# Attention score maxima reduced per query tile, with finer-grained hand-off between TensorE and VectorE

A Trainium2 kernel in raw Bass, reviewed for correctness before it was run.

## The reference

~~~python
import numpy as np
import jax
import jax.numpy as jnp
def _softmax(x, axis=-1):
    return jax.nn.softmax(x, axis=axis)
def _gelu(x):
    return jax.nn.gelu(x, approximate=True)
def _silu(x):
    return jax.nn.silu(x)
def _sigmoid(x):
    return jax.nn.sigmoid(x)
def _layernorm(x, axis=-1, eps=1e-05):
    m = jnp.mean(x, axis=axis, keepdims=True)
    v = jnp.var(x, axis=axis, keepdims=True)
    return (x - m) / jnp.sqrt(v + eps)
def _scatter_add(tgt, idx, src, axis=0):
    return tgt.at[idx].add(src)
def _segment_sum(src, seg, n):
    return jax.ops.segment_sum(src, seg, n)
kernel_name = 'mk_decoder_postln_d1_seqx_r4_9a6dfa'
def setup_inputs(seed: int=0):
    np.random.seed(seed)
    _w = jnp.asarray
    def _rec_inputs():
        import jax
        import jax.numpy as jnp
        _rk = jax.random.key(seed)
        x = -0.000125 + 0.9999 * jax.random.normal(jax.random.fold_in(_rk, 1), (16, 256, 512), jnp.float32)
        _lenS = 256 - jax.random.randint(jax.random.fold_in(_rk, 7), (16,), 0, max(1, 256 // 4) + 1, jnp.int32)
        _lenS2 = 256 - jax.random.randint(jax.random.fold_in(_rk, 8), (16,), 0, max(1, 256 // 4) + 1, jnp.int32)
        _ctx_2048P = jax.random.normal(jax.random.fold_in(_rk, 11), (16, 16, 512), jnp.float32)
        _ctx_2048c = jax.random.dirichlet(jax.random.fold_in(_rk, 511), 0.3 * jnp.ones((16,), jnp.float32), (16, 256))
        _ctx_2048t = jnp.einsum('bsk,bkd->bsd', _ctx_2048c, _ctx_2048P)
        _ctx_2048t = _ctx_2048t * jax.lax.rsqrt(jnp.mean(jnp.square(_ctx_2048t)) + 1e-12) * 0.953939
        ctx_2048 = -1.52775e-05 + 0.999936 * (_ctx_2048t + 0.3 * jax.random.normal(jax.random.fold_in(_rk, 611), (16, 256, 512), jnp.float32))
        return (x, ctx_2048)
    x, ctx_2048 = _rec_inputs()
    def _L0_attn_setup():
        import jax, jax.numpy as jnp
        import numpy as np
        DIM = 512
        HEADS = 16
        HEAD_DIM = DIM // HEADS
        RANK = 16
        ALPHA = 8.0
        SCALING = ALPHA / RANK
        SCALE = HEAD_DIM ** (-0.5)
        def lora_linear(x, W, b, Bm, Am):
            out = jnp.einsum('bld,od->blo', x, W) + b
            upd = jnp.einsum('blr,or->blo', jnp.einsum('bld,rd->blr', x, Bm), Am)
            return out + SCALING * upd
        def _split(t):
            B, L, D = t.shape
            return t.reshape(B, L, HEADS, HEAD_DIM).transpose(0, 2, 1, 3)
        key = jax.random.key(seed)
        ks = jax.random.split(key, 20)
        B, L = (4, 512)
        x = jax.random.normal(ks[0], (B, L, DIM), dtype=jnp.float32)
        s = 0.02
        inp = {'x': x}
        for i, name in enumerate(['q', 'k', 'v', 'o']):
            inp[f'W{name}'] = jax.random.normal(ks[1 + 4 * i], (DIM, DIM), jnp.float32) * s
            inp[f'b{name}'] = jax.random.normal(ks[2 + 4 * i], (DIM,), jnp.float32) * s
            inp[f'B{name}'] = jax.random.normal(ks[3 + 4 * i], (RANK, DIM), jnp.float32) * s
            inp[f'A{name}'] = jax.random.uniform(ks[4 + 4 * i], (DIM, RANK), jnp.float32, -0.1, 0.1)
        return inp
    _L0_attn_all = _L0_attn_setup()
    _L0_attn_in = {k: v for k, v in _L0_attn_all.items() if k in ('Wq', 'bq', 'Bq', 'Aq', 'Wk', 'bk', 'Bk', 'Ak', 'Wv', 'bv', 'Bv', 'Av', 'Wo', 'bo', 'Bo', 'Ao')}
    del _L0_attn_all
    def _L0_xattn_setup():
        import jax, jax.numpy as jnp
        import numpy as np
        NUM_HEADS = 16
        key = jax.random.key(seed)
        k1, k2, k3 = jax.random.split(key, 3)
        B, S, D = (4, 1024, 512)
        q = jax.random.normal(k1, (B, S, D), dtype=jnp.float32)
        k = jax.random.normal(k2, (B, S, D), dtype=jnp.float32)
        v = jax.random.normal(k3, (B, S, D), dtype=jnp.float32)
        decay = jnp.full((1, NUM_HEADS, 1), 0.9, dtype=jnp.float32)
        return {'q': q, 'k': k, 'v': v, 'decay': decay}
    _L0_xattn_all = _L0_xattn_setup()
    _L0_xattn_in = {k: v for k, v in _L0_xattn_all.items() if k in ('decay',)}
    del _L0_xattn_all
    def _L0_ffn_setup():
        import jax, jax.numpy as jnp
        import numpy as np
        EPS = 1e-05
        def rms_norm(x):
            return x * jax.lax.rsqrt(jnp.mean(x * x, axis=-1, keepdims=True) + EPS)
        def act_quant(x):
            scale = 127.0 / jnp.clip(jnp.max(jnp.abs(x), axis=-1, keepdims=True), 1e-05)
            q = jnp.clip(jnp.round(x * scale), -128.0, 127.0) / scale
            return x + jax.lax.stop_gradient(q - x)
        def weight_quant(w):
            scale = 1.0 / jnp.clip(jnp.mean(jnp.abs(w)), 1e-05)
            q = jnp.clip(jnp.round(w * scale), -1.0, 1.0) / scale
            return w + jax.lax.stop_gradient(q - w)
        def bitlinear158(x, w, b):
            xq = act_quant(rms_norm(x))
            wq = weight_quant(w)
            return jnp.einsum('bsd,od->bso', xq, wq) + b
        def layer_norm(x, g, b):
            mu = jnp.mean(x, axis=-1, keepdims=True)
            var = jnp.mean((x - mu) ** 2, axis=-1, keepdims=True)
            return (x - mu) * jax.lax.rsqrt(var + EPS) * g + b
        key = jax.random.key(seed)
        ks = jax.random.split(key, 3)
        d, inner = (512, 2048)
        x = jax.random.normal(ks[0], (4, 512, d), dtype=jnp.float32)
        w1 = jax.random.normal(ks[1], (inner, d), dtype=jnp.float32) * 0.02
        b1 = jnp.zeros((inner,), jnp.float32)
        ln_g = jnp.ones((inner,), jnp.float32)
        ln_b = jnp.zeros((inner,), jnp.float32)
        w2 = jax.random.normal(ks[2], (d, inner), dtype=jnp.float32) * 0.02
        b2 = jnp.zeros((d,), jnp.float32)
        return {'x': x, 'w1': w1, 'b1': b1, 'ln_g': ln_g, 'ln_b': ln_b, 'w2': w2, 'b2': b2}
    _L0_ffn_all = _L0_ffn_setup()
    _L0_ffn_in = {k: v for k, v in _L0_ffn_all.items() if k in ('w1', 'b1', 'ln_g', 'ln_b', 'w2', 'b2')}
    del _L0_ffn_all
    return {'x': x, 'ctx_2048': ctx_2048, 'L0_attn_Wq': _L0_attn_in['Wq'], 'L0_attn_bq': _L0_attn_in['bq'], 'L0_attn_Bq': _L0_attn_in['Bq'], 'L0_attn_Aq': _L0_attn_in['Aq'], 'L0_attn_Wk': _L0_attn_in['Wk'], 'L0_attn_bk': _L0_attn_in['bk'], 'L0_attn_Bk': _L0_attn_in['Bk'], 'L0_attn_Ak': _L0_attn_in['Ak'], 'L0_attn_Wv': _L0_attn_in['Wv'], 'L0_attn_bv': _L0_attn_in['bv'], 'L0_attn_Bv': _L0_attn_in['Bv'], 'L0_attn_Av': _L0_attn_in['Av'], 'L0_attn_Wo': _L0_attn_in['Wo'], 'L0_attn_bo': _L0_attn_in['bo'], 'L0_attn_Bo': _L0_attn_in['Bo'], 'L0_attn_Ao': _L0_attn_in['Ao'], 'L0_xattn_decay': _L0_xattn_in['decay'], 'L0_ffn_w1': _L0_ffn_in['w1'], 'L0_ffn_b1': _L0_ffn_in['b1'], 'L0_ffn_ln_g': _L0_ffn_in['ln_g'], 'L0_ffn_ln_b': _L0_ffn_in['ln_b'], 'L0_ffn_w2': _L0_ffn_in['w2'], 'L0_ffn_b2': _L0_ffn_in['b2']}
def reference(x, ctx_2048, L0_attn_Wq, L0_attn_bq, L0_attn_Bq, L0_attn_Aq, L0_attn_Wk, L0_attn_bk, L0_attn_Bk, L0_attn_Ak, L0_attn_Wv, L0_attn_bv, L0_attn_Bv, L0_attn_Av, L0_attn_Wo, L0_attn_bo, L0_attn_Bo, L0_attn_Ao, L0_xattn_decay, L0_ffn_w1, L0_ffn_b1, L0_ffn_ln_g, L0_ffn_ln_b, L0_ffn_w2, L0_ffn_b2):
    import jax
    import jax.numpy as jnp
    def _L0_attn_ref(x, Wq, bq, Bq, Aq, Wk, bk, Bk, Ak, Wv, bv, Bv, Av, Wo, bo, Bo, Ao):
        import jax, jax.numpy as jnp
        import numpy as np
        DIM = 512
        HEADS = 16
        HEAD_DIM = DIM // HEADS
        RANK = 16
        ALPHA = 8.0
        SCALING = ALPHA / RANK
        SCALE = HEAD_DIM ** (-0.5)
        def lora_linear(x, W, b, Bm, Am):
            out = jnp.einsum('bld,od->blo', x, W) + b
            upd = jnp.einsum('blr,or->blo', jnp.einsum('bld,rd->blr', x, Bm), Am)
            return out + SCALING * upd
        def _split(t):
            B, L, D = t.shape
            return t.reshape(B, L, HEADS, HEAD_DIM).transpose(0, 2, 1, 3)
        q = _split(lora_linear(x, Wq, bq, Bq, Aq))
        k = _split(lora_linear(x, Wk, bk, Bk, Ak))
        v = _split(lora_linear(x, Wv, bv, Bv, Av))
        scores = jnp.einsum('bhqd,bhkd->bhqk', q, k) * SCALE
        attn = jax.nn.softmax(scores, axis=-1)
        out = jnp.einsum('bhqk,bhkd->bhqd', attn, v)
        B, H, L, hd = out.shape
        out = out.transpose(0, 2, 1, 3).reshape(B, L, H * hd)
        return lora_linear(out, Wo, bo, Bo, Ao)
    def _L0_xattn_ref(q, k, v, decay):
        import jax, jax.numpy as jnp
        import numpy as np
        NUM_HEADS = 16
        B, S, D = q.shape
        H = NUM_HEADS
        hd = D // H
        qh = q.reshape(B, S, H, hd)
        kh = k.reshape(B, S, H, hd)
        vh = v.reshape(B, S, H, hd)
        kv = kh * vh
        kv_t = jnp.moveaxis(kv, 1, 0)
        d = decay
        def step(r, inc):
            r = d * r + inc
            return (r, r)
        r0 = jnp.zeros((B, H, hd), dtype=q.dtype)
        _, rs = jax.lax.scan(step, r0, kv_t)
        out = qh * jnp.moveaxis(rs, 0, 1)
        return out.reshape(B, S, D)
    def _L0_ffn_ref(x, w1, b1, ln_g, ln_b, w2, b2):
        import jax, jax.numpy as jnp
        import numpy as np
        EPS = 1e-05
        def rms_norm(x):
            return x * jax.lax.rsqrt(jnp.mean(x * x, axis=-1, keepdims=True) + EPS)
        def act_quant(x):
            scale = 127.0 / jnp.clip(jnp.max(jnp.abs(x), axis=-1, keepdims=True), 1e-05)
            q = jnp.clip(jnp.round(x * scale), -128.0, 127.0) / scale
            return x + jax.lax.stop_gradient(q - x)
        def weight_quant(w):
            scale = 1.0 / jnp.clip(jnp.mean(jnp.abs(w)), 1e-05)
            q = jnp.clip(jnp.round(w * scale), -1.0, 1.0) / scale
            return w + jax.lax.stop_gradient(q - w)
        def bitlinear158(x, w, b):
            xq = act_quant(rms_norm(x))
            wq = weight_quant(w)
            return jnp.einsum('bsd,od->bso', xq, wq) + b
        def layer_norm(x, g, b):
            mu = jnp.mean(x, axis=-1, keepdims=True)
            var = jnp.mean((x - mu) ** 2, axis=-1, keepdims=True)
            return (x - mu) * jax.lax.rsqrt(var + EPS) * g + b
        h = jax.nn.silu(bitlinear158(x, w1, b1))
        h = jax.nn.gelu(h, approximate=False)
        h = layer_norm(h, ln_g, ln_b)
        return bitlinear158(h, w2, b2)
    x = _layernorm(x + _L0_attn_ref(x, L0_attn_Wq, L0_attn_bq, L0_attn_Bq, L0_attn_Aq, L0_attn_Wk, L0_attn_bk, L0_attn_Bk, L0_attn_Ak, L0_attn_Wv, L0_attn_bv, L0_attn_Bv, L0_attn_Av, L0_attn_Wo, L0_attn_bo, L0_attn_Bo, L0_attn_Ao), axis=-1)
    x = _layernorm(x + _L0_xattn_ref(x, ctx_2048, ctx_2048, L0_xattn_decay), axis=-1)
    x = _layernorm(x + _L0_ffn_ref(x, L0_ffn_w1, L0_ffn_b1, L0_ffn_ln_g, L0_ffn_ln_b, L0_ffn_w2, L0_ffn_b2), axis=-1)
    return x
_drawn_inputs = setup_inputs
def setup_inputs(seed=0):
    import zlib
    import numpy as np
    out = dict(_drawn_inputs(seed))
    spreads = {'L0_xattn_decay': (0.8999999761581421, 0.2),
     'L0_ffn_b1': (0.0, 0.1),
     'L0_ffn_ln_g': (1.0, 0.2),
     'L0_ffn_ln_b': (0.0, 0.1),
     'L0_ffn_b2': (0.0, 0.1)}
    factors = {'L0_attn_Wq': 7.53,
     'L0_attn_bq': 8.0,
     'L0_attn_Bq': 8.0,
     'L0_attn_Aq': 8.0,
     'L0_attn_Wk': 7.456,
     'L0_attn_bk': 200.0,
     'L0_attn_Bk': 8.0,
     'L0_attn_Ak': 8.0,
     'L0_attn_Wv': 2.823,
     'L0_attn_bv': 4.982,
     'L0_attn_Bv': 8.0,
     'L0_attn_Av': 8.0,
     'L0_attn_Bo': 8.0,
     'L0_attn_Ao': 8.0,
     'L0_attn_bo': 31.404}
    for name, (base, spread) in spreads.items():
        noise = np.random.default_rng([zlib.crc32(name.encode()), seed]).standard_normal(out[name].shape)
        drawn = base * np.exp(spread * noise) if base else spread * noise
        out[name] = jnp.asarray(drawn.astype(out[name].dtype))
    for name, factor in factors.items():
        out[name] = (out[name] * factor).astype(out[name].dtype)
    return out
~~~

## The kernel before

This version passed the check below.

Parts that the change does not touch are left out, as marked.

~~~python
from contextlib import ExitStack
import numpy as np
import concourse.bass as bass
from concourse import mybir
F32 = mybir.dt.float32
F32R = mybir.dt.float32r
BF16 = mybir.dt.bfloat16
FP8 = mybir.dt.float8e4
ACT = mybir.ActivationFunctionType
ALU = mybir.AluOpType
AX_X = mybir.AxisListType.X
P = 128
NB = 16
T = 256
NT = T // P
D = 512
KC = D // P
HEADS = 16
HD = D // HEADS
GH = P // HD
NG = HEADS // GH
RANK = 16
LORA_SCALE = 8.0 / RANK
SM_SCALE = float(HD) ** -0.5
INNER = 2048
FC = INNER // P
FW = 512
NF = INNER // FW
EPS = 1e-5
QMAX = 127.0
SCAN_SCALE = 2.0 ** -48
SCAN_EPS = EPS * SCAN_SCALE * SCAN_SCALE
STATE_MAX = 1e16
VAR_LIMIT = float(np.finfo(np.float32).max) / D * SCAN_SCALE * SCAN_SCALE
ROUND = 12582912.0
NPART = 3
NROW = NPART * NPART
NROWS = 3
def decoder_kernel(nc, x, xT, ctxT, W, L, bq, bk, bv, bo, decay, w1T, b1, ln_g, ln_b, w2T, b2, out):
    b1_scratch = nc.dram_tensor("b1_scratch", (NPART, INNER), BF16, kind="Internal").ap()
    with ExitStack() as ctx:
        def sb(name, shape, dt):
            return ctx.enter_context(nc.sbuf_tensor(name, shape, dt))
# ... lines 44 to 70 left out
        ones_wide = sb("ones_wide", [P, P], F32R)
        neg_max = sb("neg_max", [P, GH, NT], F32)
        zeros = sb("zeros", [P, GH, NT], F32)
        sums_T = sb("sums_T", [P, T // HD, HD], F32)
        inverse_T = sb("inverse_T", [P, T // HD], F32)
        inverse = sb("inverse", [P, T], F32)
        probs = sb("probs", [P, NT, GH, T], F32)
        attn = sb("attn", [P, T], F32)
        attn_hi = sb("attn_hi", [P, KC, T], F32R)
        attn_lo = sb("attn_lo", [P, KC, T], F32R)
        rows = [sb(f"rows{i}", [P, NT, D], F32) for i in range(NROWS)]
        ctx_sb = sb("ctx_sb", [P, KC, T], F32)
        stats = sb("stats", [P, 3, NT, 6], F32)
        mean_var = sb("mean_var", [P, 3, NT, 2], F32)
        rstd = sb("rstd", [P, 3, 4, NT], F32)
        qx = sb("qx", [P, 12, NT], F32)
        x_round = sb("x_round", [P, NT, D], F32)
        b1_cols = sb("b1_cols", [P, NPART, FC], F32)
        b1_parts = sb("b1_parts", [P, NPART, FC], BF16)
        xq = sb("xq", [P, NT, D + P], BF16)
        xqT = sb("xqT", [P, NT, KC + 1, P], BF16)
        h = [sb(f"h{i}", [P, INNER], F32) for i in range(2 * NT)]
        hqT = sb("hqT", [P, FC, P], BF16)
        junk = sb("junk", [P, INNER], BF16)
        fz = sb("fz", [P, NT, 12], F32)
        fz_last = sb("fz_last", [P, NT, 12], F32)
        fs = sb("fs", [P, NT, 8], F32)
        wave = ctx.enter_context(nc.psum_tensor("wave", [P, GH, FW], F32))
        bank = [wave[:, i, :] for i in range(GH)]
        bank += [ctx.enter_context(nc.psum_tensor(f"bank{i}", [P, FW], F32))[:, :] for i in range(GH, 8)]
        sems = {}
        def sem(name):
            sems[name] = ctx.enter_context(nc.semaphore(name))
            return sems[name]
        u_const = sem("u_const")
        u_gain = sem("u_gain")
        u_w = {n: sem(f"u_w{n}") for n in "qkvo"}
        u_lora = {n: sem(f"u_lora{n}") for n in "qkvo"}
        u_pool = sem("u_pool")
        u_zero = sem("u_zero")
        u_merge = sem("u_merge")
        u_merged = sem("u_merged")
        u_hi = sem("u_hi")
        u_lo = sem("u_lo")
        u_lo_late = sem("u_lo_late")
        u_rows = sem("u_rows")
        u_fold = sem("u_fold")
        u_bo = sem("u_bo")
        u_b1 = sem("u_b1")
        u_b1_out = sem("u_b1_out")
        u_b1_in = sem("u_b1_in")
        u_ffw = [sem(f"u_ffw{i}") for i in range(2 * NT)]
        u_abs = sem("u_abs")
        u_tot = sem("u_tot")
        u_scale = sem("u_scale")
        u_mul = sem("u_mul")
        u_tern = sem("u_tern")
        d_gain_dve = sem("d_gain_dve")
        d_gain_pool = sem("d_gain_pool")
        d_round = sem("d_round")
        d_zq = sem("d_zq")
        d_hqT = {k: sem(f"d_hqT{k[0]}_{k[1]}_{k[2]}") for k in ((1, 1, 0), (1, 1, 1), (0, 0, 0), (0, 0, 1), (0, 1, 0),
                                                               (0, 1, 1))}
        PE, AC, DV, PO, SP = "pe", "act", "dve", "pool", "sp"
        table = [
            (PE, "shifted_ready", 4), (PE, "scores_ready", 4), (PE, "qk_ready", 4), (PE, "v_ready", 2),
            (PE, "shiftT_ready", 4), (PE, "pv_ready", 4), (PE, "o_ready", 2), (PE, "rT_ready", 2),
            (PE, "f_ready", 8), (PE, "y_ready", 2),
            (AC, "probs_ready", 8), (AC, "v_stored", 2), (AC, "x_hi", 1), (AC, "qk_hi", 8),
            (AC, "shiftT_stored", 4),
            (AC, "ctx_squared", 1), (AC, "norm1", 2), (AC, "norm2", 2), (AC, "norm3", 2),
            (AC, "xq_stored", 1), (AC, "silu_done", 8), (AC, "zq_stored", 2),
            (AC, "gelu_done", 2), (AC, "h_var", 2), (AC, "h_normed", 2), (AC, "z_squared", 2),
            (DV, "qk_lo", 8), (DV, "max_done", 4), (DV, "shift_split", 8), (DV, "inverted", 12), (DV, "attn_done", 4),
            (DV, "scan_done", 5), (DV, "ln1", 6), (DV, "ln2", 6), (DV, "x_quant", 14),
            (DV, "z_added", 4), (DV, "z_quant", 12),
            (DV, "ln3", 6),
            (PO, "x_lo", 1), (PO, "attn_split", 8), (PO, "res1", 2), (PO, "res2", 2), (PO, "rstd1", 3),
            (PO, "rstd2", 4), (PO, "rstd3", 6), (PO, "x_rms", 4), (PO, "h_stat", 8), (PO, "g_mul", 2),
            (PO, "z_rms", 4),
            (SP, "xT_loaded", 16), (SP, "x_loaded", 16), (SP, "ctx_loaded", 16), (SP, "out_stored", 32),
            (SP, "xqT_loaded", 16), (SP, "hqT_loaded", 64),
        ]
        per = {n: k for _, n, k in table}
        S = {n: sem(n) for _, n, _ in table}
        def wait(eng, name, b, k):
            if b * per[name] + k > 0:
                eng.wait_ge(S[name], b * per[name] + k)
        def alive(j, lag):
            return 0 <= j - lag < NB
        def batches(body):
            for j in range(NB):
                body(j)
        def h_of(b, q):
            return h[NT * (b % 2) + q]
        def half_rows(b, q):
            t = h_of(b, q)[:, :].bitcast(BF16)
            return t.rearrange("p (i k) -> p i k", i=2)[:, :, 0:INNER // 2]
        def rows_of(b):
            return rows[b % NROWS]
        users = [("y", 0, 3, "ln3", 1), ("o", 0, 1, "ln1", 1), ("o", 1, 1, "ln1", 4), ("y", 1, 3, "ln3", 4),
                 ("r", 0, 1, "ln2", 1), ("r", 1, 1, "ln2", 4), ("v", 0, -1, "v_stored", 1),
                 ("v", 1, -1, "v_stored", 2)]
        users += [("f", u, 1, "silu_done", u + 1) for u in range(8)]
        bank_no = {u[:2]: 6 + i % 2 for i, u in enumerate(users)}
        LAST, PRIOR, THIRD = NB - 1, NB - 2, NB - 3
        drain_bank = {("o", LAST, 0): 7, ("o", LAST, 1): 6, ("r", LAST, 0): 2, ("r", LAST, 1): 3,
                      ("y", THIRD, 0): 0, ("y", THIRD, 1): 1, ("y", PRIOR, 0): 4, ("y", PRIOR, 1): 5,
                      ("y", LAST, 0): 6, ("y", LAST, 1): 7}
        drain_bank.update({("f", LAST, u): (4, 5, 6, 7, 0, 1, 2, 3)[u] for u in range(8)})
        def bank_of(name, index, b):
            return bank[drain_bank.get((name, b, index), bank_no[name, index])]
        def drain_hqT(b, q):
            if b == PRIOR and q == 0:
                return hqT[:, :, :]
            if b == LAST and q == 1:
                t = v_sb[PRIOR % 2][:, :, :].rearrange("p q d -> p (q d)").bitcast(BF16)
            else:
                t = probs[:, LAST - b if b == PRIOR else 0, :, :].rearrange("p i t -> p (i t)").bitcast(BF16)
            return t.rearrange("p (k t) -> p k t", t=P)
        def fz_of(b):
            return fz_last if b == LAST else fz
        X_MAX, X_AX, X_INV, X_SC, X_MUL, X_DEQ, X_IDEQ, X_R1, X_R2, X_VR, X_MS, X_RMS = range(12)
        R_VE, R_STD, R_USED, R_NB = range(4)
        Z_MAX, Z_AX, Z_INV, Z_SC, Z_MUL, Z_DEQ, Z_RMS = range(7)
        H_SUM, H_NMEAN, H_VS, H_VE, H_RSTD, H_NB, H_ZSS, H_ZMS = range(8)
        def lora(m):
            return (*rows, ctx_sb)[m][:, :, :].rearrange("p a b -> p (a b)")[:, 0:P + D]
        staged = {n: h[i][:, :] for i, n in enumerate("qkvo")}
        def flat(t):
            return t.rearrange("p a b -> p (a b)")
        def merge_bank(m, kc):
            return bank[(4 if m == 1 else 0) + kc]
        block = ctx.enter_context(nc.Block())
# ... lines 205 to 326 left out
        def _(po):
# ... lines 328 to 342 left out
            def x_lo(b):
                wait(po, "x_hi", b, 1)
                wait(po, "qk_ready", b - 1, 4)
                wait(po, "v_ready", b - 1, 2)
                po.tensor_tensor(flat(xT_lo[:, :, :]), flat(xT_in[:, :, :]), flat(xT_hi[:, :, :].bitcast(F32)),
                                 ALU.subtract).then_inc(S["x_lo"], 1)
            def attn_split(b, c):
                wait(po, "attn_done", b, c + 1)
                if c == 0:
                    wait(po, "o_ready", b - 1, 2)
# ... lines 353 to 357 left out
            def inverse_std1(b):
# ... lines 359 to 365 left out
                for q in range(NT):
                    last = po.tensor_scalar(r[:, R_NB, q:q + 1], mean_var[:, 0, q, 0:1], r[:, R_USED, q:q + 1],
                                            -1.0, ALU.mult, ALU.mult)
                last.then_inc(S["rstd1"], 1)
            def inverse_std2(b):
                r = rstd[:, 1, :, :]
# ... lines 372 to 377 left out
                for q in range(NT):
                    last = po.tensor_scalar(r[:, R_USED, q:q + 1], var[:, q:q + 1], VAR_LIMIT,
                                            r[:, R_STD, q:q + 1], ALU.is_le, ALU.mult)
                last.then_inc(S["rstd2"], 1)
                wait(po, "rstd2", b, 3)
                for q in range(NT):
                    last = po.tensor_scalar(r[:, R_NB, q:q + 1], mean_var[:, 1, q, 0:1], r[:, R_USED, q:q + 1],
                                            -1.0, ALU.mult, ALU.mult)
                last.then_inc(S["rstd2"], 1)
            def inverse_std3(b, q):
                r = rstd[:, 2, :, q:q + 1]
# ... lines 389 to 523 left out
        def _(ac):
# ... lines 525 to 527 left out
            def probs_of(b, c):
                wait(ac, "shifted_ready", b, c + 1)
                wait(ac, "pv_ready", b, c)
                for kt in range(NT):
                    ac.activation(probs[:, kt, :, :], wave[:, :, kt * T:(kt + 1) * T], ACT.Exp,
                                  scale=SM_SCALE).then_inc(S["probs_ready"], 1)
            def x_hi(b):
                wait(ac, "xT_loaded", b, 16)
                wait(ac, "qk_ready", b - 1, 4)
                wait(ac, "v_ready", b - 1, 2)
                ac.activation(flat(xT_hi[:, :, :]), flat(xT_in[:, :, :]), ACT.Identity).then_inc(S["x_hi"], 1)
            def qk_hi(b, c):
                wait(ac, "qk_ready", b, c + 1)
                wait(ac, "shifted_ready", b, c - 1)
                for i in range(2):
                    ac.activation(qk_parts[c % 2][:, 1 + i, :], bank[5][:, i * T:(i + 1) * T], ACT.Identity,
                                  bias=bias_qk[:, i, c:c + 1]).then_inc(S["qk_hi"], 1)
            def shiftT(b, c):
                wait(ac, "shiftT_ready", b, c + 1)
                wait(ac, "shifted_ready", b, c)
                ac.activation(shift_rows[:, :], bank[0][:, 0:T], ACT.Identity).then_inc(S["shiftT_stored"], 1)
            def v_store(b, q):
                wait(ac, "pv_ready", b - 2, 4)
                wait(ac, "v_ready", b, q + 1)
                ac.activation(v_sb[b % 2][:, q, :], bank_of("v", q, b), ACT.Identity).then_inc(S["v_stored"], 1)
            def ctx_square(b):
# ... lines 554 to 707 left out
                    silu(j - 1, 1)
                    gelu(j - 1, 0)
                    gelu(j - 1, 1)
            def drain_zq_store(q):
                h_halves = h_of(LAST, q)[:, :].rearrange("p (i k) -> p i k", i=2)
                for i in range(2):
                    if i == 0:
                        ac.wait_ge(d_round, q + 1)
                    else:
                        wait(ac, "z_quant", LAST, 6 * (q + 1))
                    ac.activation(half_rows(LAST, q)[:, i, :], h_halves[:, i, :], ACT.Identity,
                                  bias=neg_round[:, :]).then_inc(d_zq, 1)
            def drain():
                zq_store(THIRD, 1)
                normalise(1, LAST, 0)
                normalise(1, LAST, 1)
                h_var(PRIOR, 0)
                h_var(PRIOR, 1)
                normalise(2, LAST, 0)
                normalise(2, LAST, 1)
                h_norm(PRIOR, 0)
                xq_store(LAST)
                h_norm(PRIOR, 1)
                normalise(3, THIRD, 0)
                normalise(3, THIRD, 1)
                silu(LAST, 0)
                z_square(PRIOR, 0)
                silu(LAST, 1)
                z_square(PRIOR, 1)
                gelu(LAST, 0)
                gelu(LAST, 1)
                h_var(LAST, 0)
                h_var(LAST, 1)
                h_norm(LAST, 0)
                h_norm(LAST, 1)
                zq_store(PRIOR, 0)
                zq_store(PRIOR, 1)
                z_square(LAST, 0)
                z_square(LAST, 1)
                drain_zq_store(0)
                drain_zq_store(1)
                for b in (PRIOR, LAST):
                    for q in range(NT):
                        normalise(3, b, q)
            batches(body)
            drain()
        @block.vector
        def _(dv):
            def merge(m, n):
                dv.wait_ge(u_w[n], 16)
                dv.wait_ge(u_merge, m + 1)
                for kc in range(KC):
                    w = staged[n][:, kc * D:(kc + 1) * D]
                    dv.scalar_tensor_tensor(w, merge_bank(m, kc)[:, :], LORA_SCALE, w, ALU.mult,
                                            ALU.add).then_inc(u_merged, 1)
            def weight_lo(m, n):
                dv.wait_ge(u_hi, m + 1)
                dv.tensor_tensor(flat(w_lo[n][:, :, :]), staged[n], flat(w_hi[n][:, :, :].bitcast(F32)),
                                 ALU.subtract).then_inc(u_lo, 1)
            def maxima(b, c):
                wait(dv, "scores_ready", b, c + 1)
                dv.tensor_reduce(neg_max[:, :, :],
                                 wave[:, :, :].rearrange("p j (t k) -> p j t k", t=NT), axis=AX_X,
                                 op=ALU.max, negate=True).then_inc(S["max_done"], 1)
                high = shift[:, :, :, 0].rearrange("p t j -> p j t")
                low = shift[:, :, :, 1].rearrange("p t j -> p j t")
                wait(dv, "max_done", b, c + 1)
                wait(dv, "shiftT_ready", b, c)
                dv.tensor_tensor(high.bitcast(F32R), neg_max[:, :, :], zeros[:, :, :],
                                 ALU.add).then_inc(S["shift_split"], 1)
                wait(dv, "shift_split", b, 2 * c + 1)
                dv.tensor_tensor(low, neg_max[:, :, :], high, ALU.subtract).then_inc(S["shift_split"], 1)
            def qk_lo(b, c):
                wait(dv, "qk_hi", b, 2 * (c + 1))
                for i in range(2):
                    parts = qk_parts[c % 2]
                    dv.scalar_tensor_tensor(parts[:, 3 * i, :], bank[5][:, i * T:(i + 1) * T],
                                            bias_qk[:, i, c:c + 1], parts[:, 1 + i, :].bitcast(F32), ALU.add,
                                            ALU.subtract).then_inc(S["qk_lo"], 1)
            def attn_norm(b, c):
                wait(dv, "pv_ready", b, c + 1)
                dv.transpose(flat(sums_T[:, :, :]), bank[4][:, T:2 * T]).then_inc(S["inverted"], 1)
                wait(dv, "inverted", b, 3 * c + 1)
                dv.reciprocal(inverse_T[:, :], sums_T[:, :, 0]).then_inc(S["inverted"], 1)
                wait(dv, "inverted", b, 3 * c + 2)
                dv.transpose(inverse[:, :].rearrange("p (a b) -> p a b", b=HD),
                             inverse_T[:, :].unsqueeze(2).to_broadcast([P, T // HD, HD])
                             ).then_inc(S["inverted"], 1)
                wait(dv, "inverted", b, 3 * (c + 1))
                wait(dv, "attn_split", b, 2 * c)
                dv.tensor_tensor(attn[:, :], bank[4][:, 0:T], inverse[:, :], ALU.mult).then_inc(S["attn_done"], 1)
            def scan(b):
                wait(dv, "ctx_squared", b, 1)
                for c in range(KC):
                    dv.tensor_tensor_scan(ctx_sb[:, c, :], decay_col[:, c:c + 1].to_broadcast([P, T]),
                                          ctx_sb[:, c, :], 0.0, ALU.mult, ALU.add).then_inc(S["scan_done"], 1)
                wait(dv, "scan_done", b, KC)
                dv.tensor_scalar(flat(ctx_sb[:, :, :]), flat(ctx_sb[:, :, :]), STATE_MAX, -STATE_MAX, ALU.min,
                                 ALU.max).then_inc(S["scan_done"], 1)
            def statistics(ln, b, q, k, tile_rows):
                name = f"ln{ln}"
                wait(dv, name, b, k)
                dv.bn_stats(stats[:, ln - 1, q, :], tile_rows).then_inc(S[name], 1)
                wait(dv, name, b, k + 1)
                dv.bn_aggr(mean_var[:, ln - 1, q, :], stats[:, ln - 1, q, :]).then_inc(S[name], 1)
            def layernorm1_sum(b, q):
                wait(dv, "o_ready", b, q + 1)
                wait(dv, "res1", b, q + 1)
                dv.tensor_tensor(rows_of(b)[:, q, :], bank_of("o", q, b), rows_of(b)[:, q, :],
                                 ALU.add).then_inc(S["ln1"], 1)
                statistics(1, b, q, 3 * q + 1, rows_of(b)[:, q, :])
            def layernorm2_sum(b, q):
                wait(dv, "rT_ready", b, q + 1)
                wait(dv, "norm1", b, q + 1)
                dv.scalar_tensor_tensor(rows_of(b)[:, q, :], bank_of("r", q, b), SCAN_SCALE, rows_of(b)[:, q, :],
                                        ALU.add, ALU.mult).then_inc(S["ln2"], 1)
                statistics(2, b, q, 3 * q + 1, rows_of(b)[:, q, :])
            def quantise_x(b):
                if b == 0:
                    dv.wait_ge(u_zero, 2)
                def f(k):
                    return qx[:, k, :]
                step = [0]
                def done(ins):
                    step[0] += 1
                    ins.then_inc(S["x_quant"], 1)
                    wait(dv, "x_quant", b, step[0])
                wait(dv, "norm2", b, 2)
                wait(dv, "silu_done", b - 1, 8)
                wait(dv, "xqT_loaded", b - 1, 16)
                done(dv.tensor_reduce(f(X_MAX), rows_of(b)[:, :, :], axis=AX_X, op=ALU.max,
                                      apply_absolute_value=True))
                wait(dv, "x_rms", b, 4)
                done(dv.tensor_tensor(f(X_AX), f(X_MAX), f(X_RMS), ALU.mult))
                done(dv.tensor_scalar(f(X_INV), f(X_AX), 1e-5, 1.0 / QMAX, ALU.max, ALU.mult))
                done(dv.reciprocal(f(X_SC), f(X_INV)))
                done(dv.tensor_tensor(f(X_MUL), f(X_SC), f(X_RMS), ALU.mult))
# ... lines 845 to 866 left out
            def z_max(b, q):
                wait(dv, "z_added", b, 2 * q + 1)
                dv.tensor_reduce(fz_of(b)[:, q, Z_MAX:Z_MAX + 1], h_of(b, q)[:, :], axis=AX_X, op=ALU.max,
                                 apply_absolute_value=True).then_inc(S["z_added"], 1)
            def quantise_z(b, q):
                def f(k):
# ... lines 873 to 880 left out
                done(dv.tensor_tensor(f(Z_AX), f(Z_MAX), f(Z_RMS), ALU.mult))
                done(dv.tensor_scalar(f(Z_INV), f(Z_AX), 1e-5, 1.0 / QMAX, ALU.max, ALU.mult))
                done(dv.reciprocal(f(Z_SC), f(Z_INV)))
                done(dv.tensor_tensor(f(Z_MUL), f(Z_SC), f(Z_RMS), ALU.mult))
# ... lines 885 to 903 left out
            def ternary(n):
# ... lines 905 to 907 left out
                dv.wait_ge(u_mul, 2 * n + 1)
                dv.tensor_scalar(w, w, ROUND + 1.0, ROUND - 1.0, ALU.min, ALU.max).then_inc(u_mul, 1)
            def weight_scale(g):
                dv.wait_ge(u_gain, 16 * 6)
                dv.wait_ge(u_abs, 4 * (g + 1))
                dv.tensor_reduce(w_sum[:, g:g + 1], w_abs[:, 4 * g:4 * g + 4], axis=AX_X,
                                 op=ALU.add).then_inc(u_scale, 1)
                dv.wait_ge(u_tot, g + 1)
                dv.tensor_scalar(w_mean[:, g:g + 1], bank[7][:, 0:1], 1.0 / (D * INNER), 1e-5, ALU.mult,
                                 ALU.max).then_inc(u_scale, 1)
                dv.wait_ge(u_scale, 3 * g + 2)
                dv.reciprocal(w_scale[:, g:g + 1], w_mean[:, g:g + 1]).then_inc(u_scale, 1)
# ... lines 920 to 925 left out
            dv.wait_ge(u_const, 16 * 4)
            qk_lo(0, 0)
            merge(3, "o")
            qk_lo(0, 1)
            dv.wait_ge(u_pool, 9)
            maxima(0, 0)
# ... lines 932 to 946 left out
            def body(j):
# ... lines 948 to 951 left out
                if alive(j, 0):
                    maxima(j, 1)
                    attn_norm(j, 0)
                    qk_lo(j, 2)
                if alive(j, 1):
                    layernorm1_sum(j - 1, 1)
# ... lines 958 to 964 left out
                if alive(j, 0):
                    qk_lo(j, 3)
                if alive(j, 3):
                    layernorm3_sum(j - 3, 1)
# ... lines 969 to 981 left out
                if alive(j, -1):
                    qk_lo(j + 1, 0)
                if alive(j, 1):
                    quantise_x(j - 1)
# ... lines 986 to 994 left out
                if alive(j, -1):
                    qk_lo(j + 1, 1)
                if alive(j, 2):
                    z_max(j - 2, 1)
# ... lines 999 to 1009 left out
                layernorm3_sum(THIRD, 0)
                layernorm3_sum(THIRD, 1)
                quantise_x(LAST)
                gain(PRIOR, 0)
                z_add(PRIOR, 0)
                z_max(PRIOR, 0)
                z_add(PRIOR, 1)
                z_max(PRIOR, 1)
                quantise_z(PRIOR, 0)
                quantise_z(PRIOR, 1)
                gain(LAST, 0)
                z_add(LAST, 0)
                z_max(LAST, 0)
                z_add(LAST, 1)
                quantise_z(LAST, 0)
                z_max(LAST, 1)
                quantise_z(LAST, 1)
                for b in (PRIOR, LAST):
                    for q in range(NT):
                        layernorm3_sum(b, q)
            batches(body)
            drain()
        @block.tensor
        def _(pe):
            def lora_product(m):
                t = lora(m)
                pe.wait_ge(u_lora["qkvo"[m]], 16)
                if m >= 2:
                    pe.wait_ge(u_merged, KC * m if m == 3 else KC)
                for kc in range(KC):
                    at = slice(kc * HD, (kc + 1) * HD)
                    last = pe.matmul(merge_bank(m, kc)[:, :], t[at, 0:P], t[at, P:P + D], start=True, stop=True)
                last.then_inc(u_merge, 1)
            for m in range(3):
                lora_product(m)
            def split_product(psum, terms, first=True, final=True):
                pairs = [p for lh, ll, rh, rl in terms for p in ((lh, rh), (lh, rl), (ll, rh))]
                for i, (lhsT, rhs) in enumerate(pairs):
                    last = pe.matmul(psum, lhsT, rhs, start=(first and i == 0), stop=(final and i == len(pairs) - 1))
                return last
            def qk(b, c):
                wait(pe, "x_lo", b, 1)
                wait(pe, "qk_lo", b, 2 * c)
                for i, n in enumerate("qk"):
                    last = split_product(
                        bank[5][:, i * T:(i + 1) * T],
                        [(w_hi[n][:, kc, c * P:(c + 1) * P], w_lo[n][:, kc, c * P:(c + 1) * P],
                          xT_hi[:, kc, :], xT_lo[:, kc, :]) for kc in range(KC)])
                last.then_inc(S["qk_ready"], 1)
            def scores(b, c):
                wait(pe, "qk_lo", b, 2 * (c + 1))
                wait(pe, "probs_ready", b, 2 * c)
                parts = qk_parts[c % 2]
                for qt in range(NT):
                    for i, (qp, kp) in enumerate(((0, 2), (1, 2), (1, 3))):
                        for head in range(GH):
                            at = slice(head * HD, (head + 1) * HD)
                            last = pe.matmul(bank[head][:, qt * T:(qt + 1) * T],
                                             parts[at, qp, qt * P:(qt + 1) * P], parts[at, kp, :],
                                             start=(i == 0), stop=(i == 2))
                last.then_inc(S["scores_ready"], 1)
            def shiftT(b, c):
                wait(pe, "shift_split", b, 2 * (c + 1))
                for qt in range(NT):
                    last = pe.transpose(bank[0][:, qt * P:(qt + 1) * P],
                                        shift[:, qt, :, :].rearrange("p j r -> p (j r)"), ident[:, :])
                last.then_inc(S["shiftT_ready"], 1)
            def shifted(b, c):
                wait(pe, "shiftT_stored", b, c + 1)
                parts = qk_parts[c % 2]
                for kt in range(NT):
                    ks = slice(kt * P, (kt + 1) * P)
                    for i, (qp, kp) in enumerate(((0, 2), (1, 2), (1, 3), (None, None))):
                        for head in range(GH):
                            at = slice(head * HD, (head + 1) * HD)
                            keys = ones_wide[at, :] if kp is None else parts[at, kp, ks]
                            queries = shift_rows[at, :] if qp is None else parts[at, qp, :]
                            last = pe.matmul(bank[head][:, kt * T:(kt + 1) * T], keys, queries,
                                             start=(i == 0), stop=(i == 3))
                last.then_inc(S["shifted_ready"], 1)
            def weighted(b, c):
                wait(pe, "attn_done", b, c)
                wait(pe, "v_stored", b, 2)
                wait(pe, "probs_ready", b, 2 * (c + 1))
                for kt in range(NT):
                    for i in range(GH):
                        ch = (GH * c + i) * HD
                        pe.matmul(bank[4][i * HD:(i + 1) * HD, 0:T], v_sb[b % 2][:, kt, ch:ch + HD], probs[:, kt, i, :],
                                  start=(kt == 0), stop=(kt == NT - 1))
                for kt in range(NT):
                    for i in range(GH):
                        last = pe.matmul(bank[4][i * HD:(i + 1) * HD, T:2 * T], ones[:, :], probs[:, kt, i, :],
                                         start=(kt == 0), stop=(kt == NT - 1))
                last.then_inc(S["pv_ready"], 1)
            def take(j, name, index, needs, b, k):
                at = [u[:2] for u in users].index((name, index))
                where = bank_no[name, index]
                for back in range(1, len(users) + 1):
                    n = (at - back) % len(users)
                    prior, i, lag, reader, count_read = users[n]
                    it = j - (1 if n >= at else 0)
                    if bank_no[prior, i] == where and alive(it, lag):
                        wait(pe, reader, it - lag, count_read)
                        break
                wait(pe, needs, b, k)
                return bank[where]
            def v(j, q):
                p = take(j, "v", q, "x_lo", j + 1, 1)
                split_product(p[:, :], [(xT_hi[:, kc, q * P:(q + 1) * P], xT_lo[:, kc, q * P:(q + 1) * P],
                                         w_hi["v"][:, kc, :], w_lo["v"][:, kc, :])
                                        for kc in range(KC)]).then_inc(S["v_ready"], 1)
            def o_terms(q, kcs):
                return [(attn_hi[:, kc, q * P:(q + 1) * P], attn_lo[:, kc, q * P:(q + 1) * P],
                         w_hi["o"][:, kc, :], w_lo["o"][:, kc, :]) for kc in kcs]
            def o_first_half(j, q):
                p = take(j, "o", q, "attn_split", j - 1, 8)
                split_product(p[:, :], o_terms(q, (0, 1)), final=False)
            def o_second_half(j, q):
                split_product(bank_of("o", q, j - 1)[:, :], o_terms(q, (2, 3)), first=False).then_inc(S["o_ready"], 1)
            def r(j, q):
                r_product(take(j, "r", q, "scan_done", j - 1, 5), q)
            def r_product(p, q):
                for kc in range(KC):
                    last = pe.transpose(p[:, kc * P:(kc + 1) * P], ctx_sb[:, kc, q * P:(q + 1) * P], ident[:, :])
                last.then_inc(S["rT_ready"], 1)
            def f(j, u):
                f_product(take(j, "f", u, "xqT_loaded", j - 1, 16), u)
            def f_product(p, u):
# ... lines 1138 to 1140 left out
                pe.matmul(p[:, :], xqT[:, q, KC, :], b1_rows[:, n * FW:(n + 1) * FW], start=False,
                          stop=True).then_inc(S["f_ready"], 1)
            def y(j, q):
                p = take(j, "y", q, "hqT_loaded", j - 3, 32 * (q + 1))
                for k in range(FC):
                    last = pe.matmul(p[:, :], hqT[:, k, :], w2[:, k, :], start=(k == 0), stop=(k == FC - 1))
                last.then_inc(S["y_ready"], 1)
            def drain_o(q, reader, b, count_read):
                wait(pe, reader, b, count_read)
# ... lines 1150 to 1154 left out
            def drain_y(b, q):
                for k in range(FC):
# ... lines 1157 to 1162 left out
                    rows_T = hqT[:, :, :] if b == THIRD else drain_hqT(b, q)
                    last = pe.matmul(bank_of("y", q, b)[:, :], rows_T[:, k, :], w2[:, k, :], start=(k == 0),
                                     stop=(k == FC - 1))
                last.then_inc(S["y_ready"], 1)
            def drain():
                wait(pe, "attn_split", LAST, 8)
# ... lines 1169 to 1176 left out
                wait(pe, "xqT_loaded", LAST, 16)
                drain_f(0, "attn_done", LAST, 4)
                drain_f(1, "qk_lo", LAST, 8)
                drain_f(2, "ln1", LAST, 4)
                drain_f(3, "ln1", LAST, 1)
# ... lines 1182 to 1188 left out
            def weight_total(g):
# ... lines 1190 to 1192 left out
                else:
                    wait(pe, "ln1", 0, 1)
                pe.matmul(bank[7][:, 0:1], ones[:, 0:1].to_broadcast([P, P]), w_sum[:, g:g + 1], start=True,
                          stop=True).then_inc(u_tot, 1)
                pe.wait_ge(u_scale, 3 * g + 2)
            pe.wait_ge(u_lo, 2)
# ... lines 1199 to 1204 left out
            for kc in range(KC):
                last = pe.matmul(bank[4][:, :], bv_col[:, kc:kc + 1].to_broadcast([P, P]),
                                 staged["o"][:, kc * D:(kc + 1) * D], start=(kc == 0), stop=(kc == KC - 1))
            last.then_inc(u_fold, 1)
            pe.wait_ge(u_pool, 9)
            shiftT(0, 0)
# ... lines 1211 to 1282 left out
def kernel(**inputs):
# ... lines 1284 to 1311 left out
    ap = {n: nc.dram_tensor(n, v.shape, mybir.dt.from_np(v.dtype), kind="ExternalInput").ap()
          for n, v in arrays.items()}
    out = nc.dram_tensor("out", (NB, T, D), F32, kind="ExternalOutput").ap()
# ... lines 1315 to 1321 left out
~~~

## The change

The row maxima of the attention scores are now taken one 128-query tile at a time. TensorE signals `scores_ready` after each tile's matmuls instead of once per head group, and VectorE reduces that tile into its column of `neg_max` while TensorE computes the next tile. The aim is to hide half of the maximum reduction behind the score matmuls and shorten the path to the shift. The per-batch counts of `scores_ready` and `max_done` go from 4 to 8 to match.

~~~diff
--- before.py
+++ after.py
@@ -132,17 +132,17 @@
         d_hqT = {k: sem(f"d_hqT{k[0]}_{k[1]}_{k[2]}") for k in ((1, 1, 0), (1, 1, 1), (0, 0, 0), (0, 0, 1), (0, 1, 0),
                                                                (0, 1, 1))}
         PE, AC, DV, PO, SP = "pe", "act", "dve", "pool", "sp"
         table = [
-            (PE, "shifted_ready", 4), (PE, "scores_ready", 4), (PE, "qk_ready", 4), (PE, "v_ready", 2),
+            (PE, "shifted_ready", 4), (PE, "scores_ready", 8), (PE, "qk_ready", 4), (PE, "v_ready", 2),
             (PE, "shiftT_ready", 4), (PE, "pv_ready", 4), (PE, "o_ready", 2), (PE, "rT_ready", 2),
             (PE, "f_ready", 8), (PE, "y_ready", 2),
             (AC, "probs_ready", 8), (AC, "v_stored", 2), (AC, "x_hi", 1), (AC, "qk_hi", 8),
             (AC, "shiftT_stored", 4),
             (AC, "ctx_squared", 1), (AC, "norm1", 2), (AC, "norm2", 2), (AC, "norm3", 2),
             (AC, "xq_stored", 1), (AC, "silu_done", 8), (AC, "zq_stored", 2),
             (AC, "gelu_done", 2), (AC, "h_var", 2), (AC, "h_normed", 2), (AC, "z_squared", 2),
-            (DV, "qk_lo", 8), (DV, "max_done", 4), (DV, "shift_split", 8), (DV, "inverted", 12), (DV, "attn_done", 4),
+            (DV, "qk_lo", 8), (DV, "max_done", 8), (DV, "shift_split", 8), (DV, "inverted", 12), (DV, "attn_done", 4),
             (DV, "scan_done", 5), (DV, "ln1", 6), (DV, "ln2", 6), (DV, "x_quant", 14),
             (DV, "z_added", 4), (DV, "z_quant", 12),
             (DV, "ln3", 6),
             (PO, "x_lo", 1), (PO, "attn_split", 8), (PO, "res1", 2), (PO, "res2", 2), (PO, "rstd1", 3),
@@ -764,15 +764,15 @@
                 dv.wait_ge(u_hi, m + 1)
                 dv.tensor_tensor(flat(w_lo[n][:, :, :]), staged[n], flat(w_hi[n][:, :, :].bitcast(F32)),
                                  ALU.subtract).then_inc(u_lo, 1)
             def maxima(b, c):
-                wait(dv, "scores_ready", b, c + 1)
-                dv.tensor_reduce(neg_max[:, :, :],
-                                 wave[:, :, :].rearrange("p j (t k) -> p j t k", t=NT), axis=AX_X,
-                                 op=ALU.max, negate=True).then_inc(S["max_done"], 1)
+                for qt in range(NT):
+                    wait(dv, "scores_ready", b, NT * c + qt + 1)
+                    dv.tensor_reduce(neg_max[:, :, qt], wave[:, :, qt * T:(qt + 1) * T], axis=AX_X, op=ALU.max,
+                                     negate=True).then_inc(S["max_done"], 1)
                 high = shift[:, :, :, 0].rearrange("p t j -> p j t")
                 low = shift[:, :, :, 1].rearrange("p t j -> p j t")
-                wait(dv, "max_done", b, c + 1)
+                wait(dv, "max_done", b, NT * (c + 1))
                 wait(dv, "shiftT_ready", b, c)
                 dv.tensor_tensor(high.bitcast(F32R), neg_max[:, :, :], zeros[:, :, :],
                                  ALU.add).then_inc(S["shift_split"], 1)
                 wait(dv, "shift_split", b, 2 * c + 1)
@@ -1066,9 +1066,9 @@
                             at = slice(head * HD, (head + 1) * HD)
                             last = pe.matmul(bank[head][:, qt * T:(qt + 1) * T],
                                              parts[at, qp, qt * P:(qt + 1) * P], parts[at, kp, :],
                                              start=(i == 0), stop=(i == 2))
-                last.then_inc(S["scores_ready"], 1)
+                    last.then_inc(S["scores_ready"], 1)
             def shiftT(b, c):
                 wait(pe, "shift_split", b, 2 * (c + 1))
                 for qt in range(NT):
                     last = pe.transpose(bank[0][:, qt * P:(qt + 1) * P],
~~~

## The check

The check is the build for the chip, then a run in the instruction-level simulator with its race detector on. The run must end, and the outputs must be finite and agree with the reference within bounds. The ways it can end:

A. it passes
B. a data race: two accesses to the same memory (SBUF, PSUM or DRAM) that nothing orders, a PSUM bank conflict among them
C. a semaphore race: a wait that different increments can meet, or an increment or clear that is not ordered with a wait and can change what the wait sees
D. deadlock or hang: instructions wait on each other for ever, whether the build finds the cycle, the simulator stops, or the run times out
E. NaN or inf turns up in an output or on the way
F. wrong values: finite, but they differ from the reference by more than the check allows
G. a read of memory that was never written or still holds another tile's data, or an access out of bounds
H. the build refuses the kernel: no space, an operand or instruction that the hardware rules do not allow, or a check of the builder such as low-precision accumulation
I. the chip stops the program with an error

## The review, before the run

**Semaphore counts.** `scores` now increments once per `qt`: 2 tiles × 4 groups = 8 per batch, matching `(PE, "scores_ready", 8)`. The wait value `NT * c + qt + 1` runs 1 to 8 within a batch, plus 8b. `max_done` gets two increments per call, also 8 per batch, and `NT * (c + 1)` gives 2, 4, 6, 8. Each semaphore has one producing engine that increments in program order, so no wait can be met by the wrong increment. No other wait on either name appears in the code shown.

**Deadlock.** TensorE does not wait on anything new. VectorE waits for earlier values than before, so no cycle appears.

**Shapes.** `wave[:, :, qt * T:(qt + 1) * T]` is [128, 4, 256]. Reducing X gives [128, 4], which matches `neg_max[:, :, qt]` with a stride of 2. The columns for `qt` are those that `scores` writes with `bank[head][:, qt * T:(qt + 1) * T]`. Both columns of `neg_max` are written before `high` and `low` read it.

**SBUF reuse of `neg_max`.** The next group's first reduce waits for `scores_ready` 2c+1. Those matmuls come after `wait(pe, "probs_ready", b, 2 * c)`. That in turn follows the shifted scores, `shiftT_stored` and `shift_split`, hence the previous `low`. This is ordered.

**Accumulation bits.** The qt=1 matmul with `start=(i == 0)` clears the written bits over the whole bank, but qt=0 is already complete and its data stays. The order of matmuls has not changed.

**PSUM banks 0 to 3.** This is the place that deserves the least trust. `wave` is [128, 4, 512] fp32, so each head owns exactly one 2 KiB bank, and the two query tiles are the two halves of the same bank. All outputs span 128 partitions, hence all four quadrants.

Take b=0, c=0:
- TensorE issues 12 matmuls for qt=0 into columns 0:256 of banks 0 to 3 and raises `scores_ready` to 1.
- With no wait, it issues 12 more for qt=1 into columns 256:512 of the same four banks.
- VectorE passes `wait(dv, "scores_ready", b, NT * c + qt + 1)` at 1 and streams 4 × 256 = 1024 elements from columns 0:256, about 1.1 µs at one element per cycle.
- Nothing orders the qt=1 matmul writes against this read. The next thing TensorE waits for from VectorE is `shift_split`, in `shiftT`, after all of qt=1 has been issued.

The bytes are disjoint, but the bank and quadrants are the same. The Trainium skill's "PSUM — Partial Sum Buffer" page states that a TensorE write and a VectorE read in one bank and quadrant at the same time collide even at disjoint columns. The hardware does not arbitrate; it raises an error and the reader may get wrong data.

The old code had one increment after both tiles, so the reduce began only when TensorE had left these banks. The rest of the kernel keeps the same discipline:
- `qk_lo` waits for `2 * (c + 1)` of `qk_hi` before its first read of bank 5, although ScalarE increments per half.
- `weighted` signals once after both halves of bank 4.
- `weight_total` holds TensorE until `u_scale` shows that bank 7 was read.

The second reduce is safe against its own tile. `shiftT` into bank 0 waits for `shift_split`, which follows both reduces. Only the first reduce overlaps a writer, and it does so in every group of every batch.

**Numerics.** The maxima are the same values in the same positions, so the arithmetic is unchanged if the overlap is tolerated. The change would pass only if the race detector compared bytes rather than banks.

Chances: A 10%, B 84%, C 2%, D 1%, E 0.5%, F 0.5%, G 0.5%, H 1%, I 0.5%.

Forecast: B

## The result

The version failed with a data race.

~~~text
PsumBankConflict: PSUM bank conflict (core 0): DVE READ(wave) and the earlier PE WRITE(wave) both use PSUM bank 0, partitions 0-31, and nothing orders them: the earlier instruction is PE instruction #85 and engine DVE is only synchronized with PE instructions through #76. Two engines may not access one 2048-byte PSUM bank within the same 32-partition quadrant at the same time, reads included and whether or not their bytes overlap (here partitions 0-127 on PE and 0-127 on DVE): the bank is one single-ported RAM per partition and the hardware does not arbitrate. On trn2 the NEFF runs to completion and NRT reports TRAINIUM_NC_ERROR_TYPE_PSUM_COLLISION (NRT_EXEC_COMPLETED_WITH_ERR, code 1004), a colliding read can return corrupted data and a colliding Activation or DVE write is mostly dropped; measured for every pairing of a PE write, an Activation read or write and a DVE read or write in one block, clean across quadrants and across banks. Order the two with a semaphore wait, or put them on different banks. (neuron-cc's scheduler fences such pairs, in a pass concourse does not run; Tile serializes the accesses to each PSUM bank.)
Prior Instruction I-7283 :  PE Matmult out=[dt.float32@wave_set+256:[[2048, 128], [1, 256]]] in=[dt.float32r@qk_parts0_set+768:[[1024, 32], [1, 256]], dt.float32r@qk_parts0_set+384:[[1024, 32], [1, 128]]] start_tensor_calc=False stop_tensor_calc=True tile_size=(32, 128) tile_position=(0, 0) 
Current Instruction I-3922 : DVE TensorReduce wait:S[scores_ready]>=1 out=[dt.float32@neg_max_set:[[8, 128], [2, 4]]] in=[dt.float32@wave_set:[[2048, 128], [512, 4], [1, 256]]] op=AluOpType.max axis=AxisListType.X negate=True  update:S[max_done]++1
~~~

## Why

The fault is the pair of lines that lets VectorE start on half of a bank. In `scores`, `last.then_inc(S["scores_ready"], 1)` moved inside `for qt in range(NT)`. In `maxima`, the read now waits with `wait(dv, "scores_ready", b, NT * c + qt + 1)`.

`wave` is [128, 4, 512] in fp32, so each head has one bank of 2048 bytes. The two query tiles are its two halves. VectorE is therefore released to read columns 0:256 while TensorE has no wait before it writes columns 256:512 of the same four banks.

The message can be counted out:
- The VectorE instruction waits for `scores_ready` >= 1. That value is `b * 8 + NT * c + qt + 1`, so this is b=0, c=0, qt=0. Its input starts at `wave_set` offset 0 and takes 256 elements from each of four banks.
- The TensorE instruction writes `wave_set+256`, so it belongs to qt=1. Its operands are `qk_parts0_set+768`, which is `kp` 3, and `+384`, which is `qp` 1 at query column 128. With `tile_position=(0, 0)` this is the third product, `(1, 3)`, of head 0.
- Each tile takes 3 products × 4 heads = 12 matmuls. That product of head 0 is the ninth of its tile. If #76 is the last matmul of qt=0, the ninth of qt=1 is #85, which is the number reported.

So the semaphore covers exactly the first tile, through #76. #77 to #88 are the second tile, and nothing orders them with the read. #85 is the last write of that tile to bank 0. The bytes are disjoint, and the message says that this makes no difference.

In the version before, the single increment came after both tiles, so the read began when all 24 matmuls were done. That version passed.

No repair is shown. The smallest one keeps both reduces but makes each wait for the whole group: replace the wait in `maxima` by `wait(dv, "scores_ready", b, NT * (c + 1))` (not run). For b=0, c=0 this asks for 2, which only #88 supplies, so every write of the group comes before the first read. It cures the conflict because the two accesses become ordered. It also gives up the overlap that the change was after. Returning to the old lines does the same.

A wait in `scores` on `max_done` before the qt=1 matmuls would also order the pair (not run), but would serialise the tiles as well. It adds a wait of TensorE on VectorE in the middle of `scores`, and whether VectorE can reach that reduce without waiting for later TensorE work depends on call order that is partly left out, so a deadlock would have to be ruled out first.

To keep the overlap, the two tiles would need different banks. Packing two heads of one tile into a bank is doubtful: the heads are separate 32-row tiles of the array, and the PSUM page of the Trainium skill warns against different row tiles writing one bank and quadrant together.

The new counts of 8 in `table`, the slice `neg_max[:, :, qt]` and the wait for `NT * (c + 1)` of `max_done` have no part in the fault.

The run stopped at the first conflict. `scores` and `maxima` contain nothing that orders the pair in any group of any batch, but parts of the order in which they are called are left out, so another wait could order it in some groups; no run shows the others. Nothing shown says whether another fault lies behind this one.

## On a chip

Yes, it would do harm whenever the two accesses overlap in time: the tool message says that the run completes with code 1004 and that a colliding read can return corrupted data, here a wrong row maximum. The Trainium skill's page "PSUM — Partial Sum Buffer" reports this as measured on trn2, for disjoint columns of a bank too. How often the streams would overlap in this kernel is not shown, but nothing in the code keeps them apart.

## The review in hindsight

The review was right. The deciding step was to map `wave` onto banks before asking whether the columns overlap: 512 fp32 values per head are one bank, so `qt * T:(qt + 1) * T` selects halves of a bank and not banks. It then looked in `scores` for a wait between the two tiles and found none.

Two sentences went further than the printed code. The first is "The next thing TensorE waits for from VectorE is `shift_split`, in `shiftT`". Parts of TensorE's program between `scores` and `shiftT` are left out, and other waits on VectorE may stand there. The argument did not need it. It is enough that `scores` itself has no wait between its first increment and the second tile's matmuls, and that no earlier wait of VectorE covers those matmuls. The message confirms the latter for b=0, c=0: VectorE is synchronized only through #76.

The second is that the first reduce overlaps a writer "in every group of every batch". With parts of the call order left out, the printed code does not prove that.

## What to carry to other kernels

When a hand-off from TensorE is split so that a reader starts earlier, work out which PSUM banks and quadrants each part occupies, not only which columns. If two parts share a bank and quadrant, the reader of the first must be ordered with the writer of the second, even though their bytes never meet. Semaphore counts that balance perfectly say nothing about this.
